# A change to a kernel

A Trainium2 kernel in raw Bass. Each change is traced through the code before it is run; then its result is given, and at the end why.

## The inputs

From the reference program:

~~~python
kernel_name = 'mk_adj_ffn_d4_adj_r2_d029d0'
~~~

The reference program's inputs, by name, type and shape:

~~~text
x: float32 [32, 256, 128]
adj: float32 [256, 256]
L0_gnn_W1: float32 [128, 128]
L0_gnn_b1: float32 [128]
L0_gnn_W2: float32 [128, 128]
L0_gnn_b2: float32 [128]
L0_ffn_gate_w: float32 [128, 8]
L0_ffn_gate_b: float32 [8]
L0_ffn_W1: float32 [8, 128, 256]
L0_ffn_b1: float32 [8, 256]
L0_ffn_W2: float32 [8, 256, 128]
L0_ffn_b2: float32 [8, 128]
L1_gnn_W1: float32 [256, 128]
L1_gnn_b1: float32 [256]
L1_gnn_g1: float32 [256]
L1_gnn_be1: float32 [256]
L1_gnn_W2: float32 [128, 256]
L1_gnn_b2: float32 [128]
L1_gnn_g2: float32 [128]
L1_gnn_be2: float32 [128]
L1_ffn_W_gat: float32 [128, 16]
L1_ffn_att_src: float32 [4, 4]
L1_ffn_att_dst: float32 [4, 4]
L1_ffn_b_gat: float32 [16]
L1_ffn_ln_gamma: float32 [16]
L1_ffn_ln_beta: float32 [16]
L1_ffn_W1: float32 [4, 128, 256]
L1_ffn_b1: float32 [4, 256]
L1_ffn_W2: float32 [4, 256, 128]
L1_ffn_b2: float32 [4, 128]
L1_ffn_edge_index: int32 [2, 524288]
L2_gnn_Wg0: float32 [128, 128]
L2_gnn_bg0: float32 [128]
L2_gnn_Wg1: float32 [128, 128]
L2_gnn_bg1: float32 [128]
L2_gnn_Wih: float32 [4, 512, 128]
L2_gnn_Whh: float32 [4, 512, 128]
L2_gnn_bih: float32 [4, 512]
L2_gnn_bhh: float32 [4, 512]
L2_ffn_router_w1: float32 [128, 64]
L2_ffn_router_b1: float32 [64]
L2_ffn_router_w2: float32 [64, 6]
L2_ffn_router_b2: float32 [6]
L2_ffn_expert_w1: float32 [6, 128, 128]
L2_ffn_expert_b1: float32 [6, 128]
L2_ffn_expert_w2: float32 [6, 128, 128]
L2_ffn_expert_b2: float32 [6, 128]
L2_ffn_expert_w3: float32 [6, 128, 128]
L2_ffn_expert_b3: float32 [6, 128]
L3_gnn_W_lin: float32 [128, 128]
L3_gnn_W_val: float32 [128, 128]
L3_gnn_a: float32 [4, 32]
L3_gnn_W_out: float32 [128, 128]
L3_gnn_src: int32 [256]
L3_gnn_dst: int32 [256]
L3_ffn_Wg: float32 [128, 8]
L3_ffn_bg: float32 [8]
L3_ffn_bias: float32 [8]
L3_ffn_W1: float32 [8, 128, 256]
L3_ffn_b1: float32 [8, 256]
L3_ffn_W2: float32 [8, 256, 128]
L3_ffn_b2: float32 [8, 128]
~~~

## The kernel

This version passes the check below. Parts that the changes do not touch are left out, as marked.

~~~python
from contextlib import ExitStack
import numpy as np
import concourse.bass as bass
from concourse import mybir
P = 128
B, N, D = 32, 256, 128
HALF = N // P
TOK = B * N
T = TOK // P
GRP = 4
NG = T // GRP
COLS = GRP * P
# ... lines 13 to 20 left out
class Chain:
    def __init__(self, eng, sem, start=0):
        self.eng, self.sem, self.start, self.n = eng, sem, start, 0
    def __call__(self, ins, lag=0):
        self.free(ins)
        self.eng.wait_ge(self.sem, self.start + self.n - lag)
    def free(self, ins):
        self.n += 1
        ins.then_inc(self.sem, 1)
# ... lines 30 to 36 left out
    def sb(self, name, shape, dt=F32):
        return self.ctx.enter_context(self.nc.sbuf_tensor(f"{self.tag}_{name}", shape, dt))
    def ps(self, name, shape, dt=F32):
        return self.ctx.enter_context(self.nc.psum_tensor(f"{self.tag}_{name}", shape, dt))
    def sem(self, name):
        return self.nc.alloc_semaphore(name=f"{self.tag}_{name}")
    def sems(self, *names):
        return [self.sem(n) for n in names]
# ... lines 45 to 49 left out
    g.ident = s.sb("ident", [P, P])
    g.ones = s.sb("ones", [P, P])
# ... lines 52 to 58 left out
        (zeroed, made) = c.sems("zeroed", "made")
# ... lines 60 to 82 left out
            def _(sp):
                src = x_in.rearrange("b (h p) d -> p (b h) d", p=P)
                sp.dma_start(g.x[:, 0:T // 2, :], src[:, 0:T // 2, :]).then_inc(loaded, 16)
                sp.dma_start(g.x[:, T // 2:T, :], src[:, T // 2:T, :]).then_inc(loaded, 16)
                sp.wait_ge(loaded, 32)
# ... lines 88 to 92 left out
            def _(sp):
                dst = out.rearrange("b (h p) d -> p (b h) d", p=P)
                sp.dma_start(dst[:, 0:T // 2, :], g.x[:, 0:T // 2, :]).then_inc(stored, 16)
                sp.dma_start(dst[:, T // 2:T, :], g.x[:, T // 2:T, :]).then_inc(stored, 16)
                sp.wait_ge(stored, 32)
# ... lines 98 to 108 left out
        stats_done, aggr_done, std_done, dve_step, norm_ready, dve_xn, act_xn, transposed, copied, loaded = s.sems(
            "stats_done", "aggr_done", "std_done", "dve_step", "norm_ready", "dve_xn", "act_xn", "transposed", "copied", "loaded")
# ... lines 111 to 115 left out
                def _(sp):
                    for dst, src in loads:
                        sp.dma_start(dst, src, allow_slow_non_contiguous=True).then_inc(loaded, 16)
                    sp.wait_ge(loaded, 16 * len(loads))
# ... lines 120 to 191 left out
        su = s.sb("su", [P, T])
# ... lines 193 to 306 left out
        py = s.ps("py", [P, 2, GRP, P])
# ... lines 308 to 358 left out
    E, _, H = W1.shape
# ... lines 360 to 375 left out
            def _(sp):
                for dst, src in pairs:
                    sp.dma_start(dst, src, allow_slow_non_contiguous=True).then_inc(loaded, 16)
                sp.wait_ge(loaded, 16 * len(pairs))
def experts3(nc, g, tag, xnT, E, W1, b1, W2, b2, W3):
    with Scope(nc, tag) as s:
        h1 = s.sb("h1", [P, 2, COLS])
# ... lines 383 to 385 left out
        py = s.ps("py", [P, 2, GRP, P])
# ... lines 387 to 447 left out
        turned, copied = s.sems("turned", "copied")
        with nc.Block() as block:
            @block.tensor
            def _(pe):
                for n, (dst, src) in enumerate(jobs):
                    if n >= 2:
                        pe.wait_ge(copied, n - 1)
                    q, p = dst.shape
                    nc.tensor.transpose(tp[0:q, n % 2, 0:p], src, g.ident[0:p, 0:p]).then_inc(turned, 1)
            @block.scalar
            def _(act):
                for n, (dst, src) in enumerate(jobs):
                    act.wait_ge(turned, n + 1)
                    q, p = dst.shape
                    nc.scalar.activation(dst, tp[0:q, n % 2, 0:p], ACT.Copy).then_inc(copied, 1)
# ... lines 463 to 478 left out
            def _(act):
                with act.Fori(0, NG // 4) as quad:
                    for j in range(4):
                        i = quad * 4 + j
                        act.wait_ge(summed, i + 1)
                        nc.scalar.activation(outT[:, bass.ds(quad * (4 * COLS) + j * COLS, COLS)], acc[:, j, :],
                                             func).then_inc(moved, 1)
def linear_T(nc, g, tag, ins, W, outs, func, bias):
    K, M = len(ins), len(outs)
# ... lines 488 to 513 left out
def to_tokens(nc, g, tag, inT, W, bias, dst, add=False):
# ... lines 515 to 561 left out
            def _(dve):
                for i in range(B // GRP):
                    dve.wait_ge(done, i + 1)
                    for nh in range(HALF):
                        dst = xv[:, bass.ts(i, GRP), nh, :]
                        last = nc.vector.tensor_tensor(dst, dst, acc[:, i % 2, nh, :, :], ALU.add)
                    last.then_inc(added, 1)
def batch_norm(nc, g, tag, chunks, gamma, beta, func):
    M = len(chunks)
# ... lines 571 to 576 left out
        stats_done, aggr_done, std_done, dve_step, affine_ready, applied = s.sems(
            "stats_done", "aggr_done", "std_done", "dve_step", "affine_ready", "applied")
# ... lines 579 to 624 left out
        dve_step, deg_done, root_done, diag_done, row_done = s.sems("dve_step", "deg_done", "root_done", "diag_done", "row_done")
# ... lines 626 to 647 left out
            def _(act):
                act.wait_ge(deg_done, 1)
                nc.scalar.activation(dinv[:, :], dinv[:, :], ACT.Sqrt).then_inc(root_done, 1)
            @block.tensor
            def _(pe):
                pe.wait_ge(diag_done, HALF)
                for h in range(HALF):
                    last = nc.tensor.matmul(drow[:, bass.ts(h, P)], g.ones[:, :], tmp[:, h, 0:P], start=True, stop=True)
                last.then_inc(row_done, 1)
# ... lines 657 to 665 left out
        gates_mm, gates_act, cell_done, tanh_done, state_done, dve_step = s.sems(
            "gates_mm", "gates_act", "cell_done", "tanh_done", "state_done", "dve_step")
# ... lines 668 to 764 left out
            def _(dve):
                nc.vector.tensor_tensor(a, a, b, ALU.add).then_inc(summed, 1)
def lstm_weights(nc, g, tag, Wih, Whh, bih, bhh, WihT, WhhT, bias):
    NP, G4, _ = Wih.shape
    K = G4 // P
# ... lines 770 to 781 left out
HEADS, EXP = 4, 4
HE = HEADS * EXP
ROWS = HE + HEADS
SUB = 8
SHIFT_ROOM = 70.0
def leaky(nc, link, out, z, slope=0.2):
# ... lines 788 to 791 left out
    LAST = TOK - 1
# ... lines 793 to 798 left out
        rows = s.sb("rows", [P, T, ROWS])
# ... lines 800 to 809 left out
            top = n.sb("top", [P, HEADS])
# ... lines 811 to 813 left out
            prod = n.sb("prod", [P, T, HEADS, EXP])
# ... lines 815 to 829 left out
                def _(pe):
                    for t in range(T):
                        last = nc.tensor.matmul(ph[:, t, :], xnT[:, bass.ts(t, P)], W_gat, start=True, stop=True)
                    last.then_inc(h_done, 1)
                @block.gpsimd
                def _(pool):
                    pool.wait_ge(top_done, 1)
                    nc.gpsimd.partition_all_reduce(topall[:, :], top[:, :], P, bass.bass_isa.ReduceOp.max).then_inc(topall_done, 1)
# ... lines 838 to 869 left out
                def _(act):
                    for k, w in enumerate((wself, wlast)):
                        act.wait_ge(exp_in, k + 1)
                        nc.scalar.activation(w[:, :, :], w[:, :, :], ACT.Exp).then_inc(exp_out, 1)
# ... lines 874 to 888 left out
                    def _(sp):
                        sp.dma_start(src[:, 0:C], edges[0, :].rearrange("(p c) -> p c", p=P)).then_inc(loaded, 16)
                        sp.dma_start(dst[:, 0:C], edges[1, :].rearrange("(p c) -> p c", p=P)).then_inc(loaded, 16)
# ... lines 892 to 917 left out
                    def _(pool):
                        pool.wait_ge(cnt_done, 1)
                        nc.gpsimd.partition_all_reduce(cntall[:, :], cnt[:, :], P, bass.bass_isa.ReduceOp.max).then_inc(cntall_done, 1)
# ... lines 921 to 931 left out
                    def _(pool):
                        nc.gpsimd.iota(rep[:, :, :], [[1, P], [0, TURN]], base=0, channel_multiplier=0,
                                       allow_small_or_imprecise_dtypes=True).then_inc(rep_done, 1)
                        nc.gpsimd.memset(zeros[:, :], 0.0).then_inc(zero_done, 1)
# ... lines 936 to 984 left out
                prod = k.sb("prod", [P, 2, ROWS, T])
                zeros = k.sb("zeros", [P, COLS])
                (marks, dve_step, split_done, idx_ready, exp_in, exp_out, hot_ready, hot_used,
                 sums_done, loop_step) = k.sems("marks", "dve_step", "split_done", "idx_ready", "exp_in", "exp_out",
# ... lines 989 to 1058 left out
                    def _(act):
                        turns = load(act)
                        with act.Fori(0, turns) as i:
                            for j in range(2):
                                act.wait_ge(exp_in, i * 2 + j + 1)
                                nc.scalar.activation(ex[:, j, :, :], ex[:, j, :, :], ACT.Exp).then_inc(exp_out, 1)
# ... lines 1065 to 1093 left out
                def _(sp):
                    for k, src_v in enumerate((b_gat, ln_g, ln_b)):
                        sp.dma_start(vec[:, k, :], src_v.partition_broadcast(P)).then_inc(loaded, 16)
                @block.scalar
                def _(act):
                    act.wait_ge(root_in, 1)
                    nc.scalar.activation(v[:, :], v[:, :], ACT.Sqrt, bias=g.eps5[:, :], scale=1.0 / HE).then_inc(root_out, 1)
# ... lines 1101 to 1137 left out
def edge_attention(nc, g, tag, W_lin, W_val, a, W_out, src, dst):
    E = src.shape[0]
    EC = E // P
    DH = D // HEADS
    with Scope(nc, tag) as s:
# ... lines 1143 to 1147 left out
        row = s.sb("row", [P, 2, E])
# ... lines 1149 to 1151 left out
        both = s.sb("both", [P, HALF, E])
# ... lines 1153 to 1156 left out
        with Scope(nc, tag + "i") as k:
# ... lines 1158 to 1163 left out
            rank = k.sb("rank", [P, EC])
            place = k.sb("place", [P, EC, E])
            spread_col = k.sb("spread_col", [P, 2, EC, P])
            loaded, zeroed, dve_step, hot_done, gathered, log_in, log_out, amat_loaded, place_done, sorted_done = k.sems(
# ... lines 1168 to 1234 left out
                def _(act):
                    act.wait_ge(log_in, 1)
                    nc.scalar.activation(lg[:, :], lg[:, :], ACT.Ln, bias=eps8[:, :]).then_inc(log_out, 1)
# ... lines 1238 to 1249 left out
        with Scope(nc, tag + "m") as k:
# ... lines 1251 to 1257 left out
            ps = k.ps("ps", [P, B, EC, HEADS])
# ... lines 1259 to 1261 left out
            (dve_step, leaky_done, dots_done, sc_done, turned, exp_in, exp_out, ex_turned, ex_copied, sum_done,
             loop_step) = k.sems("dve_step", "leaky_done", "dots_done", "sc_done", "turned", "exp_in", "exp_out",
                                 "ex_turned", "ex_copied", "sum_done", "loop_step")
            with nc.Block() as block:
                @block.vector
                def _(dve):
# ... lines 1268 to 1271 left out
                    dve.wait_ge(dots_done, 1)
# ... lines 1273 to 1276 left out
                    dve.wait_ge(turned, 1)
# ... lines 1278 to 1296 left out
                def _(act):
                    act.wait_ge(exp_in, 1)
                    nc.scalar.activation(ex[:, :], ex[:, :], ACT.Exp).then_inc(exp_out, 1)
                @block.tensor
                def _(pe):
# ... lines 1302 to 1305 left out
                    last.then_inc(dots_done, 1)
# ... lines 1307 to 1309 left out
                    last.then_inc(turned, 1)
# ... lines 1311 to 1322 left out
LEVELS = 5
POINTS = 39
# ... lines 1325 to 1327 left out
def laplacian(nc, g, tag, Bm):
    with Scope(nc, tag) as s:
# ... lines 1330 to 1335 left out
        dve_step, deg_done, root_done, diag_done, row_done = s.sems("dve_step", "deg_done", "root_done", "diag_done", "row_done")
        with nc.Block() as block:
            @block.vector
            def _(dve):
# ... lines 1340 to 1345 left out
                dve.wait_ge(root_done, 1)
# ... lines 1347 to 1351 left out
                for h in range(HALF):
                    nc.vector.tensor_scalar(tmp[:, h, 0:P], g.ident[:, :], dinv[:, h:h + 1], None,
                                            ALU.mult).then_inc(diag_done, 1)
# ... lines 1355 to 1360 left out
                dve.wait_ge(row_done, 1)
                link(nc.vector.tensor_tensor(Bm[:, :, :], Bm[:, :, :],
                                             drow[:, :].unsqueeze(1).to_broadcast([P, HALF, N]), ALU.mult))
                for h in range(HALF):
                    d = Bm[:, h, bass.ts(h, P)]
                    link(nc.vector.tensor_tensor(d, d, g.ident[:, :], ALU.subtract))
            @block.scalar
            def _(act):
                act.wait_ge(deg_done, 1)
                nc.scalar.activation(dinv[:, :], dinv[:, :], ACT.Sqrt).then_inc(root_done, 1)
            @block.tensor
            def _(pe):
                pe.wait_ge(diag_done, HALF)
# ... lines 1374 to 1536 stand in the diff
        VT = s.sb("VT", [P, HALF, N])
        L = s.sb("L", [P, HALF, P])
        LT = s.sb("LT", [P, HALF, P])
        R = s.sb("R", [P, HALF, P])
        low = s.sb("low", [P, P])
        G = s.sb("G", [P, HALF, P])
        tmp = s.sb("tmp", [P, HALF, P])
        tau = s.sb("tau", [P, HALF])
        ntau = s.sb("ntau", [P, HALF])
        W = s.sb("W", [P, N])
# ... lines 1547 to 1550 left out
        mm_done, dve_step, low_done, ready = s.sems("mm_done", "dve_step", "low_done", "ready")
        with nc.Block() as block:
            @block.gpsimd
            def _(pool):
                nc.gpsimd.affine_select(out=low[:, :], in_=g.ones[:, :], compare_op=ALU.is_gt, fill=0.0, base=0,
                                        pattern=[[-1, P]], channel_multiplier=1).then_inc(low_done, 1)
            @block.tensor
            def _(pe):
# ... lines 1559 to 1579 left out
                for b in (1, 0):
# ... lines 1581 to 1585 left out
                    nc.tensor.matmul(pb[:, 0:N], R[:, b, :], W[:, :], start=True, stop=True).then_inc(mm_done, 1)
# ... lines 1587 to 1592 left out
            def _(dve):
                tt, ts, stt = nc.vector.tensor_tensor, nc.vector.tensor_scalar, nc.vector.scalar_tensor_tensor
# ... lines 1595 to 1625 left out
                for b in (1, 0):
                    dve.wait_ge(mm_done, n + 1)
                    link(nc.vector.tensor_copy(W[:, :], pa[:, 0:N]))
                    dve.sem_inc(ready, 1)
                    dve.wait_ge(mm_done, n + 2)
                    link(ts(W[:, :], pb[:, 0:N], ntau[:, b:b + 1], None, ALU.mult))
                    dve.sem_inc(ready, 1)
                    dve.wait_ge(mm_done, n + 3)
# ... lines 1634 to 1664 stand in the diff
                    link(nc.vector.tensor_copy(eL[:, L, :], eL[:, L - 1, :]))
                    left = slice(size // 2 - 1, N, size)
                    right = slice(size // 2, N, size)
                    r = rho[:, 0:N // size]
                    link(nc.vector.scalar_tensor_tensor(r, eL[:, L, left], -1.0, eL[:, L, left], ALU.mult, ALU.max))
                    link(nc.vector.tensor_tensor(dL[:, L, left], dL[:, L, left], r, ALU.subtract))
                    link(nc.vector.tensor_tensor(dL[:, L, right], dL[:, L, right], r, ALU.subtract))
                    link(nc.vector.tensor_scalar(eL[:, L, left], eL[:, L, left], 0.0, None, ALU.mult))
def eigenvalues(nc, g, tag, dL, eL, lam):
    H = P // 2
    PER = N // H
    W = PER * POINTS
    M = N // 2
    RUNS = [19] + [18] * 6
# ... lines 1679 to 1682 left out
    first = [1 + sum(RUNS[:c]) for c in range(len(RUNS))]
    lower, upper = slice(0, H), slice(H, P)
    with Scope(nc, tag) as s:
# ... lines 1686 to 1708 left out
        ps = s.sb("ps", [P, W])
# ... lines 1710 to 1720 left out
        turned = s.ps("turned", [P, 2, W])
        (dve_step, kk_done, coeffs_set, shifts_set, scaled, rows, a_rows, signed, paired, ends_set, ends_turned, fin_set, summed,
         under_set, total_done) = s.sems("dve_step", "kk_done", "coeffs_set", "shifts_set", "scaled", "rows", "a_rows", "signed",
# ... lines 1724 to 1726 left out
        top = [first[c] + b for c, a, b in groups]
        with nc.Block() as block:
            @block.gpsimd
            def _(pool):
                nc.gpsimd.iota(kk[:, :], [[0, PER], [1, POINTS]], base=1, channel_multiplier=0,
                               allow_small_or_imprecise_dtypes=True).then_inc(kk_done, 1)
                nc.gpsimd.iota(kk0[:, :], [[1, W]], base=1, channel_multiplier=0,
                               allow_small_or_imprecise_dtypes=True).then_inc(kk_done, 1)
                nc.gpsimd.iota(idx4[:, :], [[H, PER]], base=0, channel_multiplier=0,
                               allow_small_or_imprecise_dtypes=True).then_inc(kk_done, 1)
            @block.scalar
            def _(act):
                def coefficients(turn, c, a, b):
                    for i in range(a, b):
                        nc.scalar.activation(A[:, (turn * nruns + c) % 2, i, :], shifts[:, :], ACT.Identity,
                                             bias=nd[:, first[c] + i:first[c] + i + 1]).then_inc(a_rows, 1)
                act.wait_ge(coeffs_set, 1)
                for turn in range(PASSES):
                    act.wait_ge(shifts_set, turn + 1)
                    coefficients(turn, 0, 0, RUNS[0])
                    act.wait_ge(scaled, turn * nruns + 1)
                    nc.scalar.activation(sg[:, 0:2, :], m[:, (turn * nruns) % 2, 1, :].unsqueeze(1).to_broadcast([P, 2, W]), ACT.Sign,
                                         scale=2.0 ** 60, bias=tiny[:, :]).then_inc(signed, 1)
                    coefficients(turn, 1, 0, RUNS[1])
                    for n, (c, a, b) in enumerate(groups):
                        act.wait_ge(rows, turn * (M - 1) + top[n] - 1)
                        nc.scalar.activation(sg[:, first[c] + a + 1:first[c] + b + 1, :],
                                             m[:, (turn * nruns + c) % 2, a + 2:b + 2, :], ACT.Sign,
                                             scale=2.0 ** 60, bias=tiny[:, :]).then_inc(signed, 1)
# ... lines 1756 to 1760 left out
            def _(pe):
                for turn in range(PASSES):
                    for k in range(M):
                        pe.wait_ge(paired, turn * M + k + 1)
                        nc.tensor.matmul(sums[:, :], fold[:, :] if k < M - 1 else fold_low[:, :], sg[:, k, :], start=(k == 0), stop=False)
                    pe.wait_ge(ends_set, turn + 1)
                    ends = m[:, (turn * nruns + nruns) % 2, 0:2, :]
                    nc.tensor.matmul(turned[:, :, :], swap[:, :], ends, start=True, stop=True).then_inc(ends_turned, 1)
                    pe.wait_ge(fin_set, turn + 1)
# ... lines 1770 to 1776 left out
            def _(dve):
                tt, ts, stt = nc.vector.tensor_tensor, nc.vector.tensor_scalar, nc.vector.scalar_tensor_tensor
# ... lines 1779 to 1809 left out
                for turn in range(PASSES):
# ... lines 1811 to 1817 left out
                    base, groups0 = turn * (M - 1), turn * (len(groups) + 1)
# ... lines 1819 to 1905 left out
        hot = s.sb("hot", [P, HALF, N])
# ... lines 1907 to 1917 left out
        top = s.sb("top", [P, 1])
# ... lines 1919 to 1927 left out
        last = s.sb("last", [P, PAIRS])
# ... lines 1929 to 1937 left out
        row = s.sb("row", [P, len(names)])
        v = {n: row[:, k:k + 1] for k, n in enumerate(names)}
        (dve_step, pivot_step, squares, ne2_set, nl_set, filled, top_in, top_out, rte_in, rte_out, root_in, root_out, norm_in,
         norm_out) = s.sems("dve_step", "pivot_step", "squares", "ne2_set", "nl_set", "filled", "top_in", "top_out", "rte_in",
# ... lines 1942 to 1956 left out
            def _(pe):
                pe.wait_ge(top_in, 1)
                nc.tensor.matmul(psum_top[:, :], g.ones[:, :], top[:, :], start=True, stop=True).then_inc(top_out, 1)
# ... lines 1960 to 2157 left out
def back_and_refine(nc, g, tag, Bm, VV, V, U, UT):
    with Scope(nc, tag) as s:
# ... lines 2160 to 2175 left out
        mm_done, copied, dve_step = s.sems("mm_done", "copied", "dve_step")
        with nc.Block() as block:
# ... lines 2178 to 2198 left out
            def _(dve):
                tt, ts, stt = nc.vector.tensor_tensor, nc.vector.tensor_scalar, nc.vector.scalar_tensor_tensor
# ... lines 2201 to 2240 left out
MIN_GAP = 4e-6
def laplacian_vectors(nc, g, tag, U, UT):
    with Scope(nc, tag) as s:
        Bm = s.sb("Bm", [P, HALF, N])
        VV = s.sb("VV", [P, HALF, N])
        V = s.sb("V", [P, HALF, N])
        dL = s.sb("dL", [P, LEVELS, N])
        eL = s.sb("eL", [P, LEVELS, N])
        lam = s.sb("lam", [P, HALF])
# ... lines 2250 to 2257 stand in the diff
def spread(ap):
    return ap.partition_broadcast(P)
def columns(ap):
    return ap.rearrange("(c p) -> p c", p=P)
def spectral_layer(nc, g, w):
    with Scope(nc, "l0g") as s:
        U = s.sb("U", [P, HALF, N])
        UT = s.sb("UT", [P, HALF, N])
        laplacian_vectors(nc, g, "l0g", U, UT)
        W1, W2, b1, b2 = s.sb("W1", [P, P]), s.sb("W2", [P, P]), s.sb("b1", [P, 1]), s.sb("b2", [P, P])
        loads = [(W1[:, :], w["L0_gnn_W1"]), (W2[:, :], w["L0_gnn_W2"]),
                 (b1[:, :], columns(w["L0_gnn_b1"])), (b2[:, :], spread(w["L0_gnn_b2"]))]
# ... lines 2270 to 2280 left out
        (w1, b1, w2, b2), pairs = load_experts(nc, g, s, "l0f", w[n + "W1"], w[n + "b1"], w[n + "W2"], w[n + "b2"])
# ... lines 2282 to 2287 left out
def batch_norm_layer(nc, g, w):
    n = "L1_gnn_"
    with Scope(nc, "l1g") as s:
# ... lines 2291 to 2304 left out
        halves = [y[:, 0, :], y[:, 1, :]]
# ... lines 2306 to 2313 left out
        (w1, b1, w2, b2), pairs = load_experts(nc, g, s, "l1f", w[n + "W1"], w[n + "b1"], w[n + "W2"], w[n + "b2"])
# ... lines 2315 to 2364 left out
        (w1, b1, w2, b2), pairs = load_experts(nc, g, s, "l3f", w[n + "W1"], w[n + "b1"], w[n + "W2"], w[n + "b2"])
# ... lines 2366 to 2411 left out
~~~

## The check

Each version is built for the chip and then run in the instruction-level simulator with its race detector on. The run must end, and the outputs must be finite and agree with the reference within bounds. A version can fail by a data race, a semaphore race, a deadlock, NaN or inf, wrong values, a read of memory that it has not written, or a refusal by the build. The simulator fills memory that was never written with NaN and refuses most reads of bytes that still belong to an earlier tile.

## Change 1, to the kernel above

~~~diff
--- before.py
+++ after.py
@@ -1374,163 +1374,255 @@
                 for h in range(HALF):
                     last = nc.tensor.matmul(drow[:, bass.ts(h, P)], g.ones[:, :], tmp[:, h, 0:P], start=True, stop=True)
                 last.then_inc(row_done, 1)
-def tridiagonalise(nc, g, tag, Bm, As, VV):
+def tridiagonalise(nc, g, tag, Bm, As, VV, dL, eL):
     STRIP = 32
+    LAST = N - 2
+    starts = list(range(0, LAST, STRIP))
     with Scope(nc, tag) as s:
         below = s.sb("below", [P, HALF, N])
-        sub = s.sb("sub", [P, HALF, N])
         eye = s.sb("eye", [P, HALF, N])
-        stair = s.sb("stair", [P, 2 * N])
-        hot = s.sb("hot", [P, 2 * N])
-        xr = s.sb("xr", [P, N + STRIP])
-        xm = s.sb("xm", [P, N])
-        sq = s.sb("sq", [P, N])
-        vr = s.sb("vr", [P, N])
-        ur = s.sb("ur", [P, N])
-        junk = s.sb("junk", [P, N])
-        xc = s.sb("xc", [P, HALF])
-        vc = s.sb("vc", [P, HALF])
-        uc = s.sb("uc", [P, HALF])
-        vs = s.sb("vs", [P, HALF])
-        us = s.sb("us", [P, HALF])
-        oh = s.sb("oh", [P, HALF])
-        names = ["alpha", "sgn", "n2", "root", "nb", "t", "nk", "rc", "K", "sv", "su"]
+        Z = s.sb("Z", [P, 2, HALF, 2 + 2 * STRIP])
+        Zs = s.sb("Zs", [P, HALF, 2 * STRIP])
+        ZT = s.sb("ZT", [2 * STRIP, 2, N])
+        ya = s.sb("ya", [P, HALF, N, 2])
+        junk = s.sb("junk", [P, 2, HALF, 2 * STRIP])
+        corr = s.sb("corr", [P, HALF])
+        y = s.sb("y", [P, HALF])
+        yn = s.sb("yn", [P, HALF])
+        base = s.sb("base", [P, HALF])
+        vnm = s.sb("vnm", [P, HALF])
+        NB = s.sb("NB", [P, N])
+        V1 = s.sb("V1", [P, N])
+        KV = s.sb("KV", [P, N])
+        KK = s.sb("KK", [P, N])
+        VA = s.sb("VA", [P, N])
+        pick = s.sb("pick", [P, HALF, N])
+        names = ["sgn", "al2", "root", "t1", "t2", "t3", "nk", "nkh", "kb", "c1", "g1", "g"]
         row = s.sb("row", [P, len(names)])
         w = {n: row[:, k:k + 1] for k, n in enumerate(names)}
-        av_row = s.ps("av_row", [P, 512])
-        next_row = s.ps("next_row", [P, 512])
-        (masks, zeroed, init, marks, dstep, x_ready, squared, root_done, v_ready, av_done, row_done) = s.sems(
-            "masks", "zeroed", "init", "marks", "dstep", "x_ready", "squared", "root_done", "v_ready", "av_done", "row_done")
-        columns = ((below, ALU.is_gt, 0), (sub, ALU.is_equal, -1), (eye, ALU.is_equal, 0))
-        rows = ((stair, ALU.is_gt, 1 - N), (hot, ALU.is_equal, -N))
-        MASKS = len(columns) + len(rows)
-        unroll = lambda first, end: 4 if (end - first) % 4 == 0 else 2
-        phases = [(c, min(c + STRIP, N - 2), (0, 1) if c < P else (1,), max(c - 1, 0)) for c in range(0, N - 2, STRIP)]
+        dots = s.ps("dots", [P, 512])
+        own = s.ps("own", [P, 512])
+        prod = s.ps("prod", [P, 512])
+        late = s.ps("late", [P, 512])
+        turned = s.ps("turned", [2 * STRIP, 2, N])
+        rank = s.ps("rank", [P, HALF, N])
+        diag_row = s.ps("diag_row", [P, N])
+        (masks, zeroed, init, dve_step, x_set, w_set, dots_done, own_done, prod_done, root_done, va_set, late_in, late_done, va_kept,
+         swapped, turned_done, turned_kept, rank_done, applied, kept, picked, diag_done) = s.sems(
+            "masks", "zeroed", "init", "dve_step", "x_set", "w_set", "dots_done", "own_done", "prod_done", "root_done", "va_set",
+            "late_in", "late_done", "va_kept", "swapped", "turned_done", "turned_kept", "rank_done", "applied", "kept", "picked",
+            "diag_done")
+        def halves(i):
+            return (0, 1) if i + 1 < P else (1,)
+        def strip_of(i):
+            return i // STRIP
         with nc.Block() as block:
             @block.gpsimd
             def _(pool):
-                for m, _op, _base in columns:
+                for m in (below, eye):
                     nc.gpsimd.memset(m[:, :, :], 1.0).then_inc(zeroed, 1)
-                for m, _op, _base in rows:
-                    nc.gpsimd.memset(m[:, :], 1.0).then_inc(zeroed, 1)
-                pool.wait_ge(zeroed, MASKS)
-                for m, op, base in columns:
-                    nc.gpsimd.affine_select(out=m[:, :, :], in_=m[:, :, :], compare_op=op, fill=0.0, base=base,
+                pool.wait_ge(zeroed, 2)
+                for m, op in ((below, ALU.is_gt), (eye, ALU.is_equal)):
+                    nc.gpsimd.affine_select(out=m[:, :, :], in_=m[:, :, :], compare_op=op, fill=0.0, base=0,
                                             pattern=[[P, HALF], [-1, N]], channel_multiplier=1).then_inc(masks, 1)
-                for m, op, base in rows:
-                    nc.gpsimd.affine_select(out=m[:, :], in_=m[:, :], compare_op=op, fill=0.0, base=base,
-                                            pattern=[[1, 2 * N]], channel_multiplier=0).then_inc(masks, 1)
             @block.tensor
             def _(pe):
-                def fetch(c0):
-                    for h in range(HALF):
-                        last = nc.tensor.matmul(next_row[:, c0:N], oh[:, h:h + 1].to_broadcast([P, P]), As[:, h, c0:],
-                                                start=(h == 0), stop=(h == 1))
-                    last.then_inc(row_done, 1)
                 pe.wait_ge(init, 1)
-                fetch(0)
-                for first, end, hs, c0 in phases:
-                    times = unroll(first, end)
-                    with pe.Fori(first // times, end // times) as turn:
-                        for u in range(times):
-                            i = turn * times + u
-                            pe.wait_ge(v_ready, i + 1)
-                            for h in hs:
-                                last = nc.tensor.matmul(av_row[:, c0:N], vc[:, h:h + 1].to_broadcast([P, P]), As[:, h, c0:],
-                                                        start=(h == hs[0]), stop=(h == 1))
-                            last.then_inc(av_done, 1)
-                            fetch(c0)
+                for i in range(LAST):
+                    b, J, hs = strip_of(i) % 2, i % STRIP, halves(i)
+                    r, h1 = i + 1, (i + 1) // P
+                    pe.wait_ge(x_set, i + 1)
+                    pe.wait_ge(w_set, i)
+                    if J == 0 and i > 0:
+                        pe.wait_ge(applied, strip_of(i))
+                    for h in hs:
+                        last = nc.tensor.matmul(dots[:, 0:1 + 2 * J], Z[:, b, h, 0:1].to_broadcast([P, P]), Z[:, b, h, 0:1 + 2 * J],
+                                                start=(h == hs[0]), stop=(h == 1))
+                    last.then_inc(dots_done, 1)
+                    nc.tensor.matmul(own[:, 0:1 + 2 * J], eye[:, h1, r:r + 1].to_broadcast([P, P]), Z[:, b, h1, 0:1 + 2 * J],
+                                     start=True, stop=True).then_inc(own_done, 1)
+                    for m in hs:
+                        for h in hs:
+                            last = nc.tensor.matmul(prod[:, m:m + 1], As[:, h, bass.ts(m, P)], Z[:, b, h, 0:1],
+                                                    start=(h == hs[0]), stop=(h == 1))
+                    last.then_inc(prod_done, 1)
+                    pe.wait_ge(late_in, i + 1)
+                    if i > 0:
+                        pe.wait_ge(va_kept, i)
+                    for h in hs:
+                        last = nc.tensor.matmul(late[:, 0:2], Z[:, b, h, 1 + 2 * J:2 + 2 * J].to_broadcast([P, P]), ya[:, h, r, :],
+                                                start=(h == hs[0]), stop=(h == 1))
+                    last.then_inc(late_done, 1)
+                    if J == STRIP - 1 and i + 1 < LAST:
+                        k = strip_of(i)
+                        nh = halves(i + 1)
+                        pe.wait_ge(swapped, k + 1)
+                        if k > 0:
+                            pe.wait_ge(turned_kept, 2 * k)
+                        for h in nh:
+                            last = nc.tensor.transpose(turned[:, 0, bass.ts(h, P)], Z[:, b, h, 1:1 + 2 * STRIP], g.ident[:, :])
+                        last.then_inc(turned_done, 1)
+                        for h in nh:
+                            last = nc.tensor.transpose(turned[:, 1, bass.ts(h, P)], Zs[:, h, :], g.ident[:, :])
+                        last.then_inc(turned_done, 1)
+                        pe.wait_ge(turned_kept, 2 * k + 2)
+                        c0 = nh[0] * P
+                        for m in nh:
+                            last = nc.tensor.matmul(rank[:, m, c0:], ZT[:, 1, bass.ts(m, P)], ZT[:, 0, c0:], start=True, stop=True)
+                        last.then_inc(rank_done, 1)
+                J, b = LAST % STRIP, strip_of(LAST) % 2
+                pe.wait_ge(x_set, LAST + 1)
+                pe.wait_ge(w_set, LAST)
+                nc.tensor.matmul(own[:, 0:1 + 2 * J], eye[:, 1, N - 1:N].to_broadcast([P, P]), Z[:, b, 1, 0:1 + 2 * J],
+                                 start=True, stop=True).then_inc(own_done, 1)
+                pe.wait_ge(picked, 1)
+                for h in range(HALF):
+                    last = nc.tensor.matmul(diag_row[:, :], g.ones[:, :], pick[:, h, :], start=(h == 0), stop=(h == 1))
+                last.then_inc(diag_done, 1)
             @block.scalar
             def _(act):
-                for first, end, hs, c0 in phases:
-                    times = unroll(first, end)
-                    with act.Fori(first // times, end // times) as turn:
-                        for u in range(times):
-                            i = turn * times + u
-                            act.wait_ge(x_ready, i + 1)
-                            act.sem_inc(marks, 1)
-                            below_i = N - 1 - first
-                            nc.scalar.activation(sq[:, 0:below_i], xr[:, bass.ds(i + 1, below_i)], ACT.Square,
-                                                 accum_out=w["n2"]).then_inc(squared, 1)
-                            act.wait_ge(squared, i + 1)
-                            nc.scalar.activation(w["root"], w["n2"], ACT.Sqrt).then_inc(root_done, 1)
+                for i in range(LAST):
+                    act.wait_ge(dots_done, i + 1)
+                    nc.scalar.activation(w["root"], dots[:, 0:1], ACT.Sqrt).then_inc(root_done, 1)
+                    act.wait_ge(w_set, i + 1)
+                    nc.scalar.activation(VA[:, i:i + 1], late[:, 1:2], ACT.Copy).then_inc(va_kept, 1)
+                    J, k = i % STRIP, strip_of(i)
+                    if J == STRIP - 1 or i == LAST - 1:
+                        hs = halves(k * STRIP)
+                        nc.scalar.activation(VV[:, hs[0]:, k * STRIP:i + 1], Z[:, k % 2, hs[0]:, 1:2 + 2 * J:2], ACT.Copy).then_inc(kept, 1)
+                    if J == STRIP - 1 and i + 1 < LAST:
+                        c0 = halves(i + 1)[0] * P
+                        for n in range(2):
+                            act.wait_ge(turned_done, 2 * k + n + 1)
+                            if k > 0:
+                                act.wait_ge(rank_done, k)
+                            nc.scalar.activation(ZT[:, n, c0:], turned[:, n, c0:], ACT.Copy).then_inc(turned_kept, 1)
             @block.vector
             def _(dve):
                 tt, ts, stt = nc.vector.tensor_tensor, nc.vector.tensor_scalar, nc.vector.scalar_tensor_tensor
-                first_link = Chain(dve, dstep)
-                dve.wait_ge(masks, MASKS)
-                for z in (xr, vr, ur, vs, us, row, vc):
-                    first_link.free(nc.vector.memset(z[:, :], 0.0))
-                first_link.free(nc.vector.memset(VV[:, :, :], 0.0))
-                first_link.free(nc.vector.tensor_copy(As[:, :, :], Bm[:, :, :]))
-                first_link(nc.vector.tensor_copy(oh[:, :], eye[:, :, 0]))
+                link = Chain(dve, dve_step)
+                dve.wait_ge(masks, 2)
+                link.free(nc.vector.memset(VV[:, :, :], 0.0))
+                link.free(nc.vector.memset(ya[:, :, :, :], 0.0))
+                link.free(nc.vector.memset(NB[:, :], 0.0))
+                link.free(nc.vector.memset(pick[:, :, :], 0.0))
+                link.free(nc.vector.tensor_copy(As[:, :, :], Bm[:, :, :]))
+                link(tt(Z[:, 0, :, 0], Bm[:, :, 0], below[:, :, 0], ALU.mult))
+                dve.sem_inc(x_set, 1)
                 dve.sem_inc(init, 1)
-                def update_by_u(link, hs, c0):
-                    h0 = hs[0]
-                    for h in hs:
-                        a = max(c0, h * P)
-                        link.free(nc.vector.tensor_tensor_reduce(
-                            out=junk[:, a:(h + 1) * P], in0=ur[:, a:(h + 1) * P], in1=eye[:, h, a:(h + 1) * P], scale=1.0,
-                            scalar=0.0, op0=ALU.mult, op1=ALU.add, accum_out=uc[:, h:h + 1]))
-                    link(ts(vs[:, h0:], vc[:, h0:], w["nk"], None, ALU.mult), lag=1)
-                    link(ts(us[:, h0:], uc[:, h0:], w["nk"], None, ALU.mult), lag=1)
-                    for h in hs:
-                        link.free(stt(As[:, h, c0:], ur[:, c0:], vs[:, h:h + 1], As[:, h, c0:], ALU.mult, ALU.add))
-                def update_by_v(link, hs, c0):
-                    for h in hs:
-                        link.free(stt(As[:, h, c0:], vr[:, c0:], us[:, h:h + 1], As[:, h, c0:], ALU.mult, ALU.add))
-                count = first_link.n
-                for first, end, hs, c0 in phases:
-                    STEPS = 21 + 3 * len(hs)
-                    W = N - c0
-                    h0 = hs[0]
-                    base = count
-                    times = unroll(first, end)
-                    with dve.Fori(first // times, end // times) as turn:
-                        for u in range(times):
-                            i = turn * times + u
-                            link = Chain(dve, dstep, (i - first) * STEPS + base)
-                            dve.wait_ge(dstep, link.start)
-                            at, nxt = bass.ds(i, 1), bass.ds(i + 1, 1)
-                            dve.wait_ge(row_done, i + 1)
-                            link(stt(xr[:, c0:N], ur[:, c0:], w["sv"], next_row[:, c0:N], ALU.mult, ALU.add))
-                            stt(xr[:, c0:N], vr[:, c0:], w["su"], xr[:, c0:N], ALU.mult, ALU.add).then_inc(x_ready, 1)
-                            update_by_u(link, hs, c0)
-                            dve.wait_ge(x_ready, i + 1)
-                            link(ts(w["alpha"], xr[:, nxt], 1.0, None, ALU.mult), lag=1)
-                            update_by_v(link, hs, c0)
-                            dve.wait_ge(dstep, link.start + link.n - len(hs))
-                            link.free(ts(w["sgn"], w["alpha"], 0.0, 2.0, ALU.is_ge, ALU.mult))
-                            link(ts(oh[:, :], eye[:, :, nxt].squeeze(2), 1.0, None, ALU.mult), lag=2)
-                            link(tt(xc[:, h0:], As[:, h0:, at].squeeze(2), below[:, h0:, at].squeeze(2), ALU.mult), lag=2)
-                            dve.wait_ge(root_done, i + 1)
-                            link(stt(w["nb"], w["sgn"], -1.0, w["root"], ALU.add, ALU.mult))
-                            stt(vc[:, h0:], sub[:, h0:, at].squeeze(2), w["nb"], xc[:, h0:], ALU.mult, ALU.add).then_inc(v_ready, 1)
-                            link.free(tt(xm[:, c0:], xr[:, c0:N], stair[:, bass.ds(i * -1 + (N - 1 + c0), W)], ALU.mult))
-                            link(ts(w["t"], w["alpha"], 2.0, w["nb"], ALU.mult, ALU.add), lag=1)
-                            link(stt(vr[:, c0:], hot[:, bass.ds(i * -1 + (N - 1 + c0), W)], w["nb"], xm[:, c0:], ALU.mult, ALU.add), lag=1)
-                            link(ts(w["t"], w["t"], w["nb"], w["n2"], ALU.mult, ALU.add))
-                            dve.wait_ge(v_ready, i + 1)
-                            link.free(ts(VV[:, h0:, at].squeeze(2), vc[:, h0:], 1.0, None, ALU.mult))
-                            link(ts(w["t"], w["t"], 1e-30, None, ALU.max))
-                            link(nc.vector.reciprocal(w["rc"], w["t"]))
-                            link.free(ts(w["nk"], w["rc"], -2.0, None, ALU.mult))
-                            dve.wait_ge(av_done, i + 1)
-                            link(nc.vector.tensor_tensor_reduce(out=junk[:, c0:], in0=av_row[:, c0:N], in1=vr[:, c0:], scale=1.0,
-                                                                scalar=0.0, op0=ALU.mult, op1=ALU.add, accum_out=w["K"]))
-                            link(ts(w["K"], w["K"], w["rc"], -1.0, ALU.mult, ALU.mult))
-                            link(stt(ur[:, c0:], vr[:, c0:], w["K"], av_row[:, c0:N], ALU.mult, ALU.add))
-                            link.free(ts(w["sv"], vr[:, nxt], w["nk"], None, ALU.mult))
-                            link.free(ts(w["su"], ur[:, nxt], w["nk"], None, ALU.mult))
-                            assert link.n == STEPS, (link.n, STEPS)
-                    count = base + STEPS * (end - first)
-                dve.wait_ge(row_done, N - 1)
-                dve.wait_ge(dstep, count)
-                link = Chain(dve, dstep, count)
-                update_by_u(link, hs, c0)
-                dve.wait_ge(dstep, link.start + link.n)
-                update_by_v(link, hs, c0)
-                dve.wait_ge(dstep, link.start + link.n)
+                def column(h, r, b, J):
+                    pairs = Z[:, b, h, 1:1 + 2 * J].rearrange("p (j t) -> p j t", t=2)
+                    by_row = own[:, 1:1 + 2 * J].rearrange("p (j t) -> p j t", t=2)[:, :, ::-1]
+                    return nc.vector.tensor_tensor_reduce(
+                        out=junk[:, 0, h, 0:2 * J].rearrange("p (j t) -> p j t", t=2), in0=pairs, in1=by_row, scale=1.0,
+                        scalar=As[:, h, r:r + 1], op0=ALU.mult, op1=ALU.add, accum_out=ya[:, h, r, 1:2])
+                for i in range(LAST):
+                    k, J, hs = strip_of(i), i % STRIP, halves(i)
+                    b, nb_next = k % 2, strip_of(i + 1) % 2
+                    h0, r = hs[0], i + 1
+                    x, v, wv = (Z[:, b, h0:, n] for n in (0, 1 + 2 * J, 2 + 2 * J))
+                    at = slice(i, i + 1)
+                    dve.wait_ge(root_done, i + 1)
+                    if J > 0:
+                        for h in hs:
+                            pairs = Z[:, b, h, 1:1 + 2 * J].rearrange("p (j t) -> p j t", t=2)
+                            by_dot = dots[:, 1:1 + 2 * J].rearrange("p (j t) -> p j t", t=2)[:, :, ::-1]
+                            link.free(nc.vector.tensor_tensor_reduce(
+                                out=junk[:, 1, h, 0:2 * J].rearrange("p (j t) -> p j t", t=2), in0=pairs, in1=by_dot, scale=1.0,
+                                scalar=0.0, op0=ALU.mult, op1=ALU.add, accum_out=corr[:, h:h + 1]))
+                    corr_at = link.n
+                    dve.wait_ge(own_done, i + 1)
+                    link.free(ts(w["sgn"], own[:, 0:1], 0.0, 2.0, ALU.is_ge, ALU.mult))
+                    sgn_at = link.n
+                    link.free(ts(w["al2"], own[:, 0:1], 2.0, None, ALU.mult))
+                    if J > 0:
+                        for h in hs:
+                            link.free(column(h, r, b, J))
+                    else:
+                        link.free(nc.vector.tensor_copy(ya[:, h0:, r, 1], As[:, h0:, r]))
+                    column_at = link.n
+                    dve.wait_ge(dve_step, sgn_at)
+                    link(stt(NB[:, at], w["sgn"], -1.0, w["root"], ALU.add, ALU.mult))
+                    link.free(stt(v, eye[:, h0:, r], NB[:, at], x, ALU.mult, ALU.add))
+                    v_at = link.n
+                    link.free(tt(w["t1"], w["al2"], NB[:, at], ALU.add))
+                    link.free(tt(V1[:, at], own[:, 0:1], NB[:, at], ALU.add))
+                    dve.wait_ge(prod_done, i + 1)
+                    if J > 0:
+                        dve.wait_ge(dve_step, corr_at)
+                        link.free(tt(ya[:, h0:, r, 0], prod[:, h0:HALF], corr[:, h0:], ALU.add))
+                    else:
+                        link.free(nc.vector.tensor_copy(ya[:, h0:, r, 0], prod[:, h0:HALF]))
+                    dve.wait_ge(dve_step, link.n)
+                    dve.sem_inc(late_in, 1)
+                    link(stt(w["t2"], w["t1"], NB[:, at], dots[:, 0:1], ALU.mult, ALU.add))
+                    link.free(stt(y[:, h0:], ya[:, h0:, r, 1], NB[:, at], ya[:, h0:, r, 0], ALU.mult, ALU.add))
+                    y_at = link.n
+                    link.free(ts(w["t3"], w["t2"], 1e-30, -0.5, ALU.max, ALU.mult))
+                    dve.wait_ge(dve_step, link.n)
+                    link(nc.vector.reciprocal(w["nk"], w["t3"]))
+                    link.free(tt(KV[:, at], w["nk"], V1[:, at], ALU.mult))
+                    kv_at = link.n
+                    link.free(stt(vnm[:, h0:], v, w["nk"], below[:, h0:, r], ALU.mult, ALU.mult))
+                    link.free(stt(w["nkh"], w["nk"], 0.5, w["nk"], ALU.mult, ALU.mult))
+                    link.free(ts(yn[:, h0:], y[:, h0:], w["nk"], None, ALU.mult))
+                    dve.wait_ge(dve_step, kv_at)
+                    link.free(stt(base[:, h0:], y[:, h0:], KV[:, at], ya[:, h0:, r, 1], ALU.mult, ALU.add))
+                    base_at = link.n
+                    link.free(ts(w["kb"], KV[:, at], NB[:, at], 1.0, ALU.mult, ALU.add))
+                    dve.wait_ge(dve_step, base_at)
+                    link.free(tt(base[:, h0:], base[:, h0:], below[:, h0:, r], ALU.mult))
+                    dve.wait_ge(dve_step, link.n)
+                    dve.wait_ge(late_done, i + 1)
+                    link.free(tt(w["g1"], late[:, 1:2], w["kb"], ALU.mult))
+                    g1_at = link.n
+                    link.free(tt(w["c1"], late[:, 1:2], NB[:, at], ALU.mult))
+                    c1_at = link.n
+                    dve.wait_ge(dve_step, g1_at)
+                    link.free(stt(w["g"], late[:, 0:1], KV[:, at], w["g1"], ALU.mult, ALU.add))
+                    g_at = link.n
+                    dve.wait_ge(dve_step, c1_at)
+                    link.free(ts(KK[:, at], late[:, 0:1], w["c1"], w["nkh"], ALU.add, ALU.mult))
+                    kk_at = link.n
+                    dve.wait_ge(dve_step, g_at)
+                    if J == STRIP - 1 and k > 0:
+                        dve.wait_ge(kept, k)
+                        dve.wait_ge(turned_done, 2 * k)
+                    stt(Z[:, nb_next, h0:, 0], vnm[:, h0:], w["g"], base[:, h0:], ALU.mult, ALU.add).then_inc(x_set, 1)
+                    dve.wait_ge(dve_step, kk_at)
+                    stt(wv, v, KK[:, at], yn[:, h0:], ALU.mult, ALU.add).then_inc(w_set, 1)
+                    if J == STRIP - 1 and i + 1 < LAST:
+                        nh = halves(i + 1)
+                        dve.wait_ge(w_set, i + 1)
+                        if k > 0:
+                            dve.wait_ge(turned_done, 2 * k)
+                        link(nc.vector.tensor_copy(Zs[:, nh[0]:, :].rearrange("p h (j t) -> p h j t", t=2),
+                                                   Z[:, b, nh[0]:, 1:1 + 2 * STRIP].rearrange("p h (j t) -> p h j t", t=2)[:, :, :, ::-1]))
+                        dve.sem_inc(swapped, 1)
+                        dve.wait_ge(rank_done, k + 1)
+                        c0 = nh[0] * P
+                        for m in nh:
+                            link.free(tt(As[:, m, c0:], As[:, m, c0:], rank[:, m, c0:], ALU.add))
+                        dve.wait_ge(dve_step, link.n)
+                        dve.sem_inc(applied, 1)
+                J, b = LAST % STRIP, strip_of(LAST) % 2
+                dve.wait_ge(own_done, LAST + 1)
+                link.free(column(1, N - 1, b, J))
+                link.free(ts(NB[:, LAST:LAST + 1], own[:, 0:1], -1.0, None, ALU.mult))
+                dve.wait_ge(va_kept, LAST)
+                dve.wait_ge(dve_step, link.n)
+                link.free(tt(pick[:, :, 1:N], ya[:, :, 1:N, 1], eye[:, :, 1:N], ALU.mult))
+                link(tt(pick[:, :, 0:1], Bm[:, :, 0:1], eye[:, :, 0:1], ALU.mult))
+                dve.sem_inc(picked, 1)
+                span = slice(0, LAST)
+                link.free(tt(KV[:, span], KV[:, span], VA[:, span], ALU.mult))
+                link(tt(V1[:, span], V1[:, span], V1[:, span], ALU.mult))
+                link(tt(KK[:, span], KK[:, span], V1[:, span], ALU.mult))
+                link(tt(KV[:, span], KV[:, span], KK[:, span], ALU.add))
+                dve.wait_ge(diag_done, 1)
+                link.free(nc.vector.tensor_copy(dL[:, 0, :], diag_row[:, :]))
+                link(ts(eL[:, 0, :], NB[:, :], -1.0, None, ALU.mult))
+                link(stt(dL[:, 0, 1:N - 1], KV[:, span], 2.0, dL[:, 0, 1:N - 1], ALU.mult, ALU.add))
 def apply_reflections(nc, g, tag, VV, X):
     SQUARINGS = 7
     with Scope(nc, tag) as s:
@@ -1634,31 +1726,14 @@
                     link(tt(X[:, :, :], X[:, :, :], pc[:, :].rearrange("p (h k) -> p h k", h=HALF), ALU.add))
                     dve.sem_inc(ready, 1)
                     n += 3
-def tridiagonal_rows(nc, g, tag, As, dL, eL):
+def tridiagonal_rows(nc, g, tag, dL, eL):
     with Scope(nc, tag) as s:
-        pick = s.sb("pick", [P, 2, HALF, N])
         rho = s.sb("rho", [P, N])
-        row = s.ps("row", [P, 2, N])
-        masks, zeroed, picked, rows_done, dve_step = s.sems("masks", "zeroed", "picked", "rows_done", "dve_step")
+        (dve_step,) = s.sems("dve_step")
         with nc.Block() as block:
-            @block.gpsimd
-            def _(pool):
-                for k in range(2):
-                    nc.gpsimd.affine_select(out=pick[:, k, :, :], in_=As[:, :, :], compare_op=ALU.is_equal, fill=0.0,
-                                            base=-k, pattern=[[P, HALF], [-1, N]], channel_multiplier=1).then_inc(picked, 1)
-            @block.tensor
-            def _(pe):
-                pe.wait_ge(picked, 2)
-                for k in range(2):
-                    for h in range(HALF):
-                        last = nc.tensor.matmul(row[:, k, :], g.ones[:, :], pick[:, k, h, :], start=(h == 0), stop=(h == 1))
-                last.then_inc(rows_done, 1)
             @block.vector
             def _(dve):
                 link = Chain(dve, dve_step)
-                dve.wait_ge(rows_done, 1)
-                link(nc.vector.tensor_copy(dL[:, 0, :], row[:, 0, :]))
-                link(nc.vector.tensor_copy(eL[:, 0, :], row[:, 1, :]))
                 for L in range(1, LEVELS):
                     size = N >> (L - 1)
                     link(nc.vector.tensor_copy(dL[:, L, :], dL[:, L - 1, :]))
@@ -2250,8 +2325,8 @@
         laplacian(nc, g, tag + "_lap", Bm)
         with Scope(nc, tag + "_t") as inner:
             As = inner.sb("As", [P, HALF, N])
-            tridiagonalise(nc, g, tag + "_tri", Bm, As, VV)
-            tridiagonal_rows(nc, g, tag + "_rows", As, dL, eL)
+            tridiagonalise(nc, g, tag + "_tri", Bm, As, VV, dL, eL)
+            tridiagonal_rows(nc, g, tag + "_rows", dL, eL)
         eigenvalues(nc, g, tag + "_val", dL, eL, lam)
         eigenvectors(nc, g, tag + "_vec", dL, eL, lam, V)
         back_and_refine(nc, g, tag + "_ref", Bm, VV, V, U, UT)
~~~

### Trace

1. Hunks in order.
   - Hunk 1, `tridiagonalise`: the dynamic `Fori` loops become an unrolled `for i in range(LAST)` with LAST = 254. New SBUF: `Z`, `Zs`, `ZT`, `ya`, `junk`, `corr`, `y`, `yn`, `base`, `vnm`, `NB`, `V1`, `KV`, `KK`, `VA`, `pick`. New PSUM: `dots`, `own`, `prod`, `late`, `turned`, `rank`, `diag_row`. There are 22 semaphores. `As` is now updated once per 32 steps by a rank-64 product.
   - Hunk 2, `tridiagonal_rows`: its gpsimd and tensor blocks, `pick` and `row` are gone; `dL[:, 0]` and `eL[:, 0]` now come from `tridiagonalise`.
   - Hunk 3: the call sites.

2. Space. The four [P, 512] fp32 PSUM tensors take 2048 bytes each. `turned` [64, 2, 256] is 2*256*4 = 2048 bytes, `rank` the same, and `diag_row` 1024. The sizes sum to 13,312 bytes, and with a bank for each the seven tensors take seven of the eight banks. New SBUF is roughly 20 KB against roughly 18 KB removed, so no sum is needed.

3. Start, i = 0. Vector waits `masks` 2, fills its buffers, and writes `Z[:, 0, :, 0]` under `link(...)`, which waits for everything. Then `x_set` = 1 and `init` = 1. TensorE passes `x_set` 1 and `w_set` 0. J = 0, so `dots` and `own` have width 1. ScalarE takes the root after `dots_done` 1, and Vector waits `root_done` 1 before it touches `dots`. The `dots` bank thus goes PE, ACT, DVE in turn.

4. Does any Vector scalar get read too early? `NB` waits all of `dve_step`; `t1` and `V1` follow it. `t2` follows `link.n`; `KV` follows the reciprocal under `link`; `base` waits `kv_at`; `KK` waits `c1_at`; the x write waits `g_at` and the w write waits `kk_at`. The previous x and w are not counted in `dve_step`, but `root_done` i+1 implies `dots_done` i+1, which implies `x_set` i+1 and `w_set` i. `dve.wait_ge(dve_step, g_at)` and its neighbours close this.

5. Banks `own`, `prod` and `late`. TensorE rewrites `own` and `prod` only after `x_set` i+2, behind Vector's completed reads. `late` is read by Vector for `g1`, `c1`, `g` and `KK`, and by ScalarE after `w_set` i+1, which comes after `kk_at`. TensorE rewrites it after `late_in` and `va_kept`. These banks are passed hand to hand.

6. Operands. Each Vector instruction has one PSUM tensor: `late` with `kb`, `dots` with `t1`, `own` with `pairs`. The transposes take [128, 64] to [64, 128] with the identity. The rank matmul has K = 64 and at most 256 columns, inside one bank. Acceptance of the pointer `scalar=As[...]` and of the reversed view by the builder cannot be settled from the printed lines.

7. Strip end, i = 31, k = 0, b = 0. Vector copies `Zs` after `w_set` 32, then `swapped` = 1. TensorE passes `pe.wait_ge(swapped, k + 1)`, transposes `Z` into `turned[:, 0, ...]` and increments `turned_done` to 1. It then goes straight on to `turned[:, 1, bass.ts(h, P)]`; no wait stands between them. ScalarE runs `act.wait_ge(turned_done, 2 * k + n + 1)`, which for n = 0 is 1, and reads `turned[:, 0, c0:]`.

8. Are the two planes in different banks? Plane 0 is bytes 0..1023 of the tensor and plane 1 is 1024..2047. The tensor fills 2048 bytes and the tensors declared before it are four whole banks, so both planes share bank 4, and both cover partitions 0..63. ScalarE's read of plane 0 and TensorE's writes of plane 1 are unordered. The Trainium skill's PSUM page says that a TensorE write and a ScalarE read in one bank and quadrant collide even on disjoint columns, and that nothing arbitrates. TensorE's next wait, `turned_kept` 2k+2, comes only after the second group. This is a bank conflict at every one of the seven strip ends. The other PSUM tensors are padded to 512, so they do not have this exposure.

9. Deadlock at the strip end? `turned_kept` 2 needs `turned_done` 1 and 2, which TensorE issues before waiting. Vector waits `rank_done` 1, then does `applied` = 1, which TensorE needs at i = 32. At k = 1 ScalarE waits `rank_done` 1, already met. Vector's `kept` k at J = 31 needs strip k-1 only. No cycle shows.

10. Middle, i = 127: k = 3, J = 31, b = 1. `halves(127)` tests 128 < 128 and gives (1,), so v goes only to `Z[:, 1, 1:, 63]`. ScalarE then runs `hs = halves(k * STRIP)` = `halves(96)` = (0, 1) and copies columns 1..63 of both halves to `VV[:, 0:, 96:128]`. Who wrote `Z[:, 1, 0, 63]`? Strip 1 did, at i = 63, with v over rows 64..127. So `VV[:, 0, 127]` receives the old v of step 63 where zero is due. It is finite, written data, so neither NaN nor an unwritten read arises. It gives a wrong reflector to `apply_reflections`. How far the left-out refinement hides it cannot be seen, but mixing in a whole vector is no rounding error.

11. Last trips. i = 253: J = 29, k = 7, `kept` fires through `i == LAST - 1`. Final `own` waits `x_set` 255 and `w_set` 254, both reached. `NB` column 254 is written; column 255 stays 0 from the memset. `pick` reads `ya` that was memset or written, `VA` is covered by `va_kept` 254, and `diag_done` precedes the copy to `dL`. `tridiagonal_rows` keeps only Vector work; its removed waits `picked` and `rows_done` have no remaining reader.

12. Weighing. Two faults stand: the shared `turned` bank, first met at i = 31, and the stale column at i = 127, which would show only in the final comparison. The first is unordered on every schedule and is met much earlier. The forecast is a PSUM bank conflict between TensorE and ScalarE on `turned`; if bank sharing with disjoint bytes were let through, wrong values would follow.

Verdict before the run: it fails with a data race (chance of passing: 6 in 100).

### Result

The version failed with a data race.

~~~text
PsumBankConflict: PSUM bank conflict (core 0): Activation READ(l0g_tri_turned) and the earlier PE WRITE(l0g_tri_turned) both use PSUM bank 4, partitions 0-31, and nothing orders them: the earlier instruction is PE instruction #298 and engine Activation is only synchronized with PE instructions through #296.
Prior Instruction I-652 :  PE Matmult out=[dt.float32@l0g_tri_turned_set+384:[[512, 64], [1, 128]]] in=[dt.float32@top_ident_set:[[128, 128], [1, 128]], dt.float32@l0g_tri_Zs_set+64:[[128, 128], [1, 64]]] start_tensor_calc=True stop_tensor_calc=True is_transpose=True tile_size=(128, 64) tile_position=(0, 0)  update:S[l0g_tri_turned_done]++1
Current Instruction I-3094 : ACT Activation wait:S[l0g_tri_turned_done]>=1 out=[dt.float32@l0g_tri_ZT_set:[[512, 64], [1, 256]]] in=[dt.float32@l0g_tri_turned_set:[[512, 64], [1, 256]], 0, 1, 0] func=ActivationFunctionType.Copy  update:S[l0g_tri_turned_kept]++1
~~~

## Trying a fix

Steps 7 and 8 found it: ACT I-3094 needs only `turned_done` 1 and reads bank 4, while PE I-652 (#298, offset +384, plane 1) is covered only through #296. The read must await both groups. Step 10's stale column comes from `halves(127)` and is mended too.

~~~diff
--- before.py
+++ after.py
@@ -1414,5 +1414,5 @@
             "diag_done")
         def halves(i):
-            return (0, 1) if i + 1 < P else (1,)
+            return (0, 1) if i < P else (1,)
         def strip_of(i):
             return i // STRIP
@@ -1494,5 +1494,5 @@
                         c0 = halves(i + 1)[0] * P
                         for n in range(2):
-                            act.wait_ge(turned_done, 2 * k + n + 1)
+                            act.wait_ge(turned_done, 2 * k + 2)
                             if k > 0:
                                 act.wait_ge(rank_done, k)
~~~

Both transpose groups precede TensorE's wait for `turned_kept`, so count 2k+2 is reachable and orders every ScalarE read of `turned`. With `halves(127)` equal to (0, 1), masked x and v in half 0 are zeros, so `VV` column 127 is right; strip ends still use `halves(128)`. No space is added. The remaining risk is accuracy, or a later race not reached by the first run. Chance of passing: 77 in 100.

The patched version passed the check.

The run confirms that waiting for both groups clears the conflict, a cure; the patched version was not run on a chip. It gives up copying plane 0 while plane 1 is transposed. The `halves` line was not tested alone, so its effect is not proven. "The read must await both groups" is too strong: padding each plane to 512 columns would give each its own bank, eight in all; that layout was not run.

## Why change 1 failed

The deciding rule is the Trainium skill's PSUM page: two engines may not use one bank and 32-partition quadrant at once, even on disjoint columns. Before the change, `av_row` and `next_row` had a bank each, and the two-plane `row` raised `rows_done` once, after both planes. A run on a chip could go wrong: by that page an overlap raises `PSUM_COLLISION` and the read mostly returns wrong data.

The trace in hindsight. The forecast was right; steps 7 and 8 decided it.

Step 2 is false at "roughly 20 KB against roughly 18 KB removed": in `tridiagonalise`, apart from the kept `below` and `eye`, 15,992 bytes per partition are added and 12,508 removed. Its PSUM sizes do sum to 13,312, and the seven tensors take seven of the eight banks.

Step 4 is false at "`NB` waits all of `dve_step`": before `NB` only `sgn_at` is awaited, which covers the `sgn` it reads, and `link` waits for all of `dve_step` after it. The order of `t1` and `V1` after `NB` holds.

Step 6 left the builder's acceptance open; the run reached the simulator, so the build accepted those operands.

Step 8 is false where it says that the other PSUM tensors are padded to 512: `dots`, `own`, `prod` and `late` are, but `rank` fills a bank with its two halves and `diag_row` has 256 columns. What keeps `rank` safe is that `rank_done` is raised once, after the matmuls of all its halves, and that `applied` holds TensorE back until Vector has read them.

Step 10's second fault follows from the code, but its effect on the values was not run and rested partly on left-out refinement lines. The patched version does not have it: at `i` = 127, `halves` gives (0, 1), and with `x` masked by `below` and `eye[:, 0, 128]` zero, half 0 of `v` is written as zero before the copy to `VV`.

To carry over. When one PSUM tensor is filled in parts with a semaphore raised per part, compute whether the parts share a bank and quadrant. If they do, check that nothing lets a second engine read or write one part while TensorE still writes another.
